# A change to a kernel

A Trainium2 kernel in raw Bass. Each change is traced through the code before it is run; then its result is given, and at the end why.

## The inputs

The reference program's inputs, by name, type and shape:

~~~text
x: float32 [32, 56, 56, 256]
L0_conv_dw_kernel: float32 [3, 3, 1, 256]
L0_conv_dw_bias: float32 [256]
L0_conv_pw_kernel: float32 [1, 1, 256, 256]
L0_conv_pw_bias: float32 [256]
L0_conv_gamma: float32 [256]
L0_conv_beta: float32 [256]
L0_conv_moving_mean: float32 [256]
L0_conv_moving_var: float32 [256]
L1_conv_w1: float32 [512, 512]
L1_conv_b1: float32 [512]
L1_conv_w2: float32 [512]
L1_conv_b2: float32 []
L1_conv_w_y: float32 [256]
~~~

## The kernel

This version passes the check below.

~~~python
import numpy as np
from contextlib import ExitStack
import concourse.bass as bass
from concourse import mybir
B, H, W, C = 32, 56, 56, 256
HID = 512
P = 128
CK = C // P
EPS = 1e-3
NB = 16
HALVES = B // NB
WI = P // NB
T = W // WI
COLS = W * NB
PADX = 2
RROW = (W + 2 * PADX) * NB
DROW = (W + 2) * NB
NROW = (W + 1) * NB
ROWS = HALVES * H
PAIRS = ROWS // 2
HPAIRS = H // 2
R_SLOTS, D_SLOTS, X_SLOTS, U_SLOTS, N_SLOTS = 6, 6, 2, 3, 2
XO_SLOTS, EO_SLOTS = 4, 4
PART_TILES = (4, 3)
CONV_AT = 0
ROW_AT = 21
HID_LAG = 6
FIRST_TICK = -20
TILES1 = ROWS * T
LAST_TICK = TILES1 - 1 + ROW_AT + HID_LAG + 3
CONV_TAPS = [(0, 0), (0, 1), (0, 2), (1, 0), (1, 2), (2, 0), (2, 1), (2, 2)]
RINGS = H // 2
Q = P // B
GROUPS = RINGS // Q
LEVELS = 8 * RINGS
STAGE_LEVELS = LEVELS // GROUPS
TILES = 1 + sum(STAGE_LEVELS * (GROUPS - s) for s in range(GROUPS))
WRAP_LEVEL = 6
PAD = 7
WIN = 7
HIST = PAD + LEVELS + 1
OUT_OF_RANGE = B * H * W
PRE_SLOTS, XT_SLOTS, OUT_SLOTS, BANKS, AHEAD = 6, 8, 4, 6, 4
X_BEHIND = 4
V_ROWS = 4
def ring_point(r, i):
    if i < 0 or i >= max(1, 8 * r):
        return None
    if r == 0:
        return H // 2, W // 2
    e, k = divmod(i, 2 * r)
    y, x = ((-r, -r + k), (-r + k, r), (r, r - k), (r - k, -r))[e]
    y, x = y + H // 2, x + W // 2
    return (y, x) if 0 <= y < H and 0 <= x < W else None
def live(level):
    return GROUPS - level // STAGE_LEVELS
def ring_of(g, q):
    return RINGS - Q + 1 - Q * g + q
def tile_sequence():
    seq = [(0, GROUPS)]
    for level in range(LEVELS):
        seq += [(level, g) for g in range(live(level) - 1, -1, -1)]
    return seq
SEQ = tile_sequence()
TILE_AT = {at: c for c, at in enumerate(SEQ)}
def held(c):
    level, g = SEQ[c]
    qs = [q for q in range(Q) if ring_of(g, q) >= 0 and ring_point(ring_of(g, q), level) is not None]
    assert qs and qs == list(range(qs[0], qs[-1] + 1))
    return qs[0], qs[-1] + 1
def groups_of(part, level):
    n = live(level)
    return (n // 2, n) if part == 0 else (0, n // 2)
def part_of(level, g):
    return 0 if g >= live(level) // 2 else 1
def coef_layout():
    at_in, at_own, o_in, o_own = {}, {}, 0, 0
    for level in range(LEVELS - 1):
        for part in range(2):
            g0, g1 = groups_of(part, level + 1)
            if g1 > g0:
                at_in[part, level], at_own[part, level] = o_in, o_own
                o_in += (g1 - g0 + 1) * WIN
                o_own += g1 - g0
    return at_in, at_own, o_in, o_own
AT_IN, AT_OWN, N_IN, N_OWN = coef_layout()
def wrap_of(level):
    r = (level + 2) // 8
    assert 8 * r == level + 2
    q = (r - 1) % Q
    g = (RINGS - Q + 1 + q - r) // Q
    assert ring_of(g, q) == r and g == live(level) - 1 and live(level + 1) == live(level)
    return g, q
def shape_tables():
    where = {ring_point(r, i): (r, i) for r in range(RINGS + 1) for i in range(max(1, 8 * r))
             if ring_point(r, i) is not None}
    assert len(where) == H * W
    img = np.arange(B)
    at_group = {ring_of(g, q): (g, q) for g in range(GROUPS + 1) for q in range(Q)}
    store_row = np.full((P, TILES), OUT_OF_RANGE, np.int32)
    for c, (level, g) in enumerate(SEQ):
        for q in range(*held(c)):
            y, x = ring_point(ring_of(g, q), level)
            store_row[B * q:B * (q + 1), c] = (img * H + y) * W + x
    wave_row = np.zeros((P, TILES1), np.int32)
    for h in range(HALVES):
        for y in range(H):
            for w in range(W):
                r, i = where[y, w]
                g, q = at_group[r]
                t, wl = divmod(w, WI)
                b16 = np.arange(NB)
                wave_row[wl * NB + b16, (h * H + y) * T + t] = TILE_AT[i, g] * P + q * B + 2 * b16 + h
    assert len(np.unique(wave_row)) == wave_row.size
    coef_in = np.zeros((P, N_IN), np.float32)
    coef_own = np.zeros((P, N_OWN), np.float32)
    wrap = np.zeros((P, 2, LEVELS // 8), np.float32)
    for level in range(LEVELS - 1):
        t = level + 1
        for r in range(1, RINGS + 1):
            if ring_point(r, t) is None:
                continue
            g, q = at_group[r]
            part = part_of(t, g)
            g0 = groups_of(part, t)[0]
            y, x = ring_point(r, t)
            near = [where[p] for p in ((y - 1, x), (y + 1, x), (y, x - 1), (y, x + 1)) if p in where]
            for r2, i2 in [p for p in near if p < (r, t)]:
                g2, q2 = at_group[r2]
                rows = slice(B * q2, B * (q2 + 1))
                if t == 8 * r - 1 and i2 == 0:
                    assert level % 8 == WRAP_LEVEL and wrap_of(level) == (g, q)
                    wrap[rows, 0 if r2 == r else 1, level // 8] = 1.0 / len(near)
                    continue
                d = t - i2
                if r2 == r:
                    assert d == 1
                    coef_own[rows, AT_OWN[part, level] + g - g0] = 1.0 / len(near)
                else:
                    assert r2 == r - 1 and 1 <= d <= WIN and g2 - g == (q == 0)
                    coef_in[rows, AT_IN[part, level] + (g2 - g0) * WIN + WIN - d] = 1.0 / len(near)
    part_i = np.arange(P)
    sel = np.zeros((P, V_ROWS + 2), np.float32)
    for i in range(V_ROWS):
        sel[:, i] = ((part_i < 3 * B) & (part_i % B == i)) | (part_i == 3 * B) | (part_i == 3 * B + 1)
    sel[:, V_ROWS] = part_i == 3 * B
    sel[:, V_ROWS + 1] = part_i == 3 * B + 1
    shift = np.zeros((P, 2, P), np.float32)
    shift[part_i[:P - B], 0, part_i[:P - B] + B] = 1.0
    shift[part_i[P - B:], 1, part_i[P - B:] - (P - B)] = 1.0
    return store_row, wave_row, coef_in, coef_own, wrap, sel, shift
TABLES = ("store_row", "wave_row", "coef_in", "coef_own", "wrap", "sel", "shift")
def pair_ops(k):
    return CK * len([ky for ky, kx in CONV_TAPS if 0 <= k % HPAIRS + ky - 1 < HPAIRS])
CONV_BEFORE = [sum(pair_ops(m) for m in range(k)) for k in range(PAIRS + 1)]
def conv_done_for(k_last):
    return CONV_BEFORE[k_last + 1]
def top_taps_done(k):
    return CONV_BEFORE[k] + (3 * CK if k % HPAIRS else 0)
def relu_needed(k, ky):
    return 2 * CK * (k + ky)
def row_at_tick(tick):
    R, n = divmod(tick - ROW_AT, T)
    return (R, n) if 0 <= R < ROWS else (None, n)
def build(nc, x, dwk, dwb, pwk, pwb, gamma, beta, mmean, mvar, w1, b1, w2, b2, wy,
          store_row, wave_row, coef_in, coef_own, wrap, sel, shift, s_pre, s_x, out):
    f32, f32r = mybir.dt.float32, mybir.dt.float32r
    bf16, i32 = mybir.dt.bfloat16, mybir.dt.int32
    ALU = mybir.AluOpType
    ACT = mybir.ActivationFunctionType
    AX = mybir.AxisListType
    ctx = ExitStack()
    with ctx:
        def sb(name, shape, dt=f32):
            return ctx.enter_context(nc.sbuf_tensor(name, shape, dt))
        def sem(name):
            return ctx.enter_context(nc.semaphore(name))
        relu_rows = sb("relu_rows", [P, R_SLOTS, CK, RROW])
        dw_rows = sb("dw_rows", [P, D_SLOTS, CK, DROW])
        near = sb("near", [P, N_SLOTS, CK, NROW])
        u_hi = sb("u_hi", [P, U_SLOTS, 2 * CK, HID], f32r)
        u_lo = sb("u_lo", [P, U_SLOTS, 2 * CK, HID], f32r)
        x_tok = sb("x_tok", [P, X_SLOTS, T * C])
        w_hi = sb("w_hi", [P, 2 * CK, HID], f32r)
        w_lo = sb("w_lo", [P, 2 * CK, HID], f32r)
        pw = sb("pw", [P, CK, C])
        ident = sb("ident", [P, P])
        xo = sb("xo", [P, XO_SLOTS, C])
        eo = sb("eo", [P, EO_SLOTS, HID])
        wave_idx = sb("wave_idx", [P, TILES1], i32)
        taps = sb("taps", [P, CK, 9])
        dwb_c = sb("dwb_c", [P, CK])
        bias_rows = sb("bias_rows", [P, C], bf16)
        pick = sb("pick", [P, P], bf16)
        v_rows = sb("v_rows", [P, HID])
        sel_sb = sb("sel_sb", [P, V_ROWS + 2])
        b2_col = sb("b2_col", [P, 1])
        psum = ctx.enter_context(nc.psum_tensor("psum", [P, 8, 512], f32))
        x_ps = psum[:, 0:2 * CK, :].rearrange("p (c a) n -> p c (a n)", c=CK)
        class Region:
            def __init__(self, flat, size):
                self.flat, self.size, self.at = flat, size, 0
            def take(self, size):
                a = self.flat[:, self.at:self.at + size]
                self.at += size
                assert self.at <= self.size
                return a
        in_relu = Region(relu_rows[:, :, :, :].rearrange("p a b c -> p (a b c)"), R_SLOTS * CK * RROW)
        coef_in_sb = in_relu.take(N_IN)
        coef_own_sb = in_relu.take(N_OWN)
        wrap_sb = in_relu.take(2 * (LEVELS // 8)).rearrange("p (k n) -> p k n", k=2)
        in_near = Region(near[:, :, :, :].rearrange("p a b c -> p (a b c)"), N_SLOTS * CK * NROW)
        hist = in_near.take((GROUPS + 1) * HIST).rearrange("p (g n) -> p g n", g=GROUPS + 1)
        shift_sb = in_near.take(2 * P).rearrange("p (k n) -> p k n", k=2)
        win = [in_near.take((GROUPS + 1) * WIN).rearrange("p (g n) -> p g n", n=WIN) for _ in range(2)]
        own = [in_near.take(3 * B) for _ in range(2)]
        inner = [in_near.take(3 * B + 1) for _ in range(2)]
        in_dw = Region(dw_rows[:, :, :, :].rearrange("p a b c -> p (a b c)"), D_SLOTS * CK * DROW)
        pre_t = in_dw.take(PRE_SLOTS * HID).rearrange("p (k n) -> p k n", k=PRE_SLOTS)
        x_t = in_dw.take(XT_SLOTS * C).rearrange("p (k n) -> p k n", k=XT_SLOTS)
        o_t = in_dw.take(OUT_SLOTS * C).rearrange("p (k n) -> p k n", k=OUT_SLOTS)
        store_idx = in_dw.take(TILES).bitcast(i32)
        w2_row = in_dw.take(HID)
        wy_row = in_dw.take(C)
        in_uhi = Region(u_hi[:, :, :, :].rearrange("p a b c -> p (a b c)"), U_SLOTS * 2 * CK * HID)
        v_sel = in_uhi.take(V_ROWS * HID).rearrange("p (k n) -> p k n", k=V_ROWS)
        s_rows = in_uhi.take(2 * P).rearrange("p (k n) -> p k n", k=2)
        su = Region(relu_rows[:, :, :, :].rearrange("p a b c -> p (a b c)"), R_SLOTS * CK * RROW)
        gam, bet, mme, mva, pwb_r, inv, cst, t0, t1 = (su.take(C) for _ in range(9))
        w1a = su.take(CK * HID).rearrange("p (k n) -> p k n", k=CK)
        w1b = su.take(CK * HID).rearrange("p (k n) -> p k n", k=CK)
        pw_t = su.take(CK * C).rearrange("p (k n) -> p k n", k=CK)
        cst_b = su.take(CK * P).rearrange("p (k n) -> p k n", k=CK)
        wy_b = su.take(CK * P).rearrange("p (k n) -> p k n", k=CK)
        wy_s = su.take(C)
        b1_r = su.take(HID)
        brow, brow2 = su.take(C), su.take(C)
        be = su.take(HID)
        tmp_r = u_hi[:, 0, 0:2, :]
        x_in = [sem(f"x_in{i}") for i in range(X_SLOTS)]
        wts_in = sem("wts_in")
        setup_pe, setup_v, setup_a, setup_p = sem("setup_pe"), sem("setup_v"), sem("setup_a"), sem("setup_p")
        x_transposed = sem("x_transposed")
        row_ready = sem("row_ready")
        centre_ready = sem("centre_ready")
        conv_step = sem("conv_step")
        near_step = sem("near_step")
        hi_ready = sem("hi_ready")
        lo_ready = sem("lo_ready")
        xp_ready = sem("xp_ready")
        xp_copied = sem("xp_copied")
        hid_ready = sem("hid_ready")
        hid_copied = sem("hid_copied")
        x_stored = [sem(f"x_stored{i}") for i in range(XO_SLOTS)]
        e_stored = [sem(f"e_stored{i}") for i in range(EO_SLOTS)]
        tabs_in = sem("tabs_in")
        rows_in = sem("rows_in")
        cleared = sem("cleared")
        pre_clear = sem("pre_clear")
        v_ready = sem("v_ready")
        pre_in = [sem(f"pre_in{i}") for i in range(PRE_SLOTS)]
        xt_in = [sem(f"xt_in{i}") for i in range(XT_SLOTS)]
        passed = sem("passed")
        pre_ready = sem("pre_ready")
        th_ready = sem("th_ready")
        y_ready = sem("y_ready")
        win_ready = sem("win_ready")
        in_ready = sem("in_ready")
        own_ready = sem("own_ready")
        s_turned = sem("s_turned")
        hi_row = sem("hi_row")
        s_ready = sem("s_ready")
        out_ready = sem("out_ready")
        tile_out = [sem(f"tile_out{i}") for i in range(OUT_SLOTS)]
        x_v = x.rearrange("b h (w t) c -> h b w (t c)", t=T)
        out_rows = out.rearrange("b h w c -> (b h w) c")
        def pair_rows(ring, k, c, col):
            return ring[:, 2 * (k % 3):2 * (k % 3) + 2, c, col:col + COLS]
        def near_slot(h, y):
            return near[:, (h * (H + 1) + y + 1) % N_SLOTS, :, :]
        def near_sum(R):
            return near_slot(R // H, R % H - 1)[:, :, NB:NB + COLS]
        def part_cols(part):
            a = sum(PART_TILES[:part]) * P
            return a, PART_TILES[part] * P
        block = ctx.enter_context(nc.Block())
        @block.sync
        def _(sp):
            bc = lambda a, n: a.partition_broadcast(P)
            loads = [
                (gam, bc(gamma, C)), (bet, bc(beta, C)), (mme, bc(mmean, C)), (mva, bc(mvar, C)),
                (pwb_r, bc(pwb, C)), (wy_s, bc(wy, C)), (b1_r, bc(b1, HID)), (b2_col[:, :], bc(b2, 1)),
                (pw[:, :, :], pwk.rearrange("a b (k p) n -> p (a b k) n", p=P)),
                (w1a, w1[0:C, :].rearrange("(k p) n -> p k n", p=P)),
                (w1b, w1[C:2 * C, :].rearrange("(k p) n -> p k n", p=P)),
                (wave_idx[:, :], wave_row), (sel_sb[:, :], sel),
            ]
            for dst, src in loads:
                sp.dma_start(dst, src).then_inc(wts_in, 16)
            for k in range(CK):
                sp.dma_start(taps[:, k, :], dwk.rearrange("a b o (k p) -> k p (a b o)", p=P)[k],
                             allow_slow_non_contiguous=True).then_inc(wts_in, 16)
            sp.dma_start(dwb_c[:, :], dwb.rearrange("(k p) -> p k", p=P),
                         allow_slow_non_contiguous=True).then_inc(wts_in, 16)
            for R in range(ROWS):
                if R >= X_SLOTS:
                    sp.wait_ge(x_transposed, CK * (R - X_SLOTS + 1))
                sp.dma_start(x_tok[:, R % X_SLOTS, :],
                             x_v[R % H, R // H:B:HALVES, :, :]).then_inc(x_in[R % X_SLOTS], 16)
            sp.wait_ge(conv_step, CONV_BEFORE[PAIRS])
            sp.dma_start(coef_in_sb, coef_in).then_inc(tabs_in, 16)
            sp.dma_start(coef_own_sb, coef_own).then_inc(tabs_in, 16)
            sp.dma_start(wrap_sb, wrap).then_inc(tabs_in, 16)
            sp.wait_ge(lo_ready, 4 * ROWS)
            sp.dma_start(shift_sb, shift).then_inc(tabs_in, 16)
            sp.wait_ge(xp_ready, TILES1)
            sp.dma_start(store_idx, store_row).then_inc(rows_in, 16)
            sp.dma_start(w2_row, w2.partition_broadcast(P)).then_inc(rows_in, 16)
            sp.dma_start(wy_row, wy.partition_broadcast(P)).then_inc(rows_in, 16)
            for i in range(XO_SLOTS):
                sp.wait_ge(x_stored[i], 16 * (TILES1 // XO_SLOTS))
            for i in range(EO_SLOTS):
                sp.wait_ge(e_stored[i], 16 * (TILES1 // EO_SLOTS))
            sp.wait_ge(pre_clear, 1)
            for n in range(TILES + X_BEHIND):
                c = n
                if c < TILES:
                    q0, q1 = held(c)
                    if c >= PRE_SLOTS:
                        sp.wait_ge(passed, c - PRE_SLOTS + 1)
                    sp.dma_start(pre_t[B * q0:B * q1, c % PRE_SLOTS, :],
                                 s_pre[c * P + B * q0:c * P + B * q1, :]).then_inc(pre_in[c % PRE_SLOTS], 16)
                c = n - X_BEHIND
                if c >= 0:
                    q0, q1 = held(c)
                    if c >= XT_SLOTS:
                        sp.wait_ge(out_ready, c - XT_SLOTS + 1)
                    sp.dma_start(x_t[B * q0:B * q1, c % XT_SLOTS, :],
                                 s_x[c * P + B * q0:c * P + B * q1, :]).then_inc(xt_in[c % XT_SLOTS], 16)
        @block.gpsimd
        def _(pool):
            pool.memset(ident[:, :], 0.0).then_inc(setup_p, 1)
            pool.memset(pick[:, :], 0.0)
            pool.memset(bias_rows[:, :], 0.0)
            pool.memset(dw_rows[:, :, :, :], 0.0).then_inc(setup_p, 1)
            pool.wait_ge(setup_p, 2)
            pool.affine_select(out=ident[:, :], in_=ident[:, :], compare_op=ALU.not_equal, fill=1.0,
                               base=0, pattern=[[-1, P]], channel_multiplier=1).then_inc(setup_p, 1)
            pool.wait_ge(setup_v, SETUP_V)
            pool.memset(relu_rows[:, :, :, :], 0.0).then_inc(setup_p, 1)
            for tick in range(FIRST_TICK, LAST_TICK + 1):
                n = tick - ROW_AT - 2
                if 0 <= n < TILES1:
                    pool.wait_ge(xp_copied, n + 1)
                    pool.indirect_dma_start(s_x, bass.IndirectOffsetOnAxis(wave_idx[:, n:n + 1], 0),
                                            xo[:, n % XO_SLOTS, :], None, bounds_check=TILES * P - 1,
                                            oob_is_err=False).then_inc(x_stored[n % XO_SLOTS], 16)
                n = tick - ROW_AT - HID_LAG - 2
                if 0 <= n < TILES1:
                    pool.wait_ge(hid_copied, n + 1)
                    pool.indirect_dma_start(s_pre, bass.IndirectOffsetOnAxis(wave_idx[:, n:n + 1], 0),
                                            eo[:, n % EO_SLOTS, :], None, bounds_check=TILES * P - 1,
                                            oob_is_err=False).then_inc(e_stored[n % EO_SLOTS], 16)
            pool.wait_ge(lo_ready, 4 * ROWS)
            pool.memset(hist, 0.0)
            for part in range(2):
                pool.memset(own[part], 0.0)
                last = pool.memset(inner[part], 0.0)
            last.then_inc(cleared, 1)
            pool.wait_ge(rows_in, 48)
            for c in range(TILES):
                pool.wait_ge(out_ready, c + 1)
                pool.indirect_dma_start(out_rows, bass.IndirectOffsetOnAxis(store_idx[:, c:c + 1], 0),
                                        o_t[:, c % OUT_SLOTS, :], None, bounds_check=OUT_OF_RANGE - 1,
                                        oob_is_err=False).then_inc(tile_out[c % OUT_SLOTS], 16)
            for i in range(OUT_SLOTS):
                pool.wait_ge(tile_out[i], 16 * len(range(i, TILES, OUT_SLOTS)))
        @block.scalar
        def _(act):
            act.wait_ge(setup_v, 1)
            act.activation(t1, t0, ACT.Sqrt).then_inc(setup_a, 1)
            act.wait_ge(setup_p, 4)
            for tick in range(FIRST_TICK, LAST_TICK + 1):
                n = tick - ROW_AT - HID_LAG - 1
                if 0 <= n < TILES1:
                    act.wait_ge(hid_ready, n + 1)
                    if n >= EO_SLOTS:
                        act.wait_ge(e_stored[n % EO_SLOTS], 16 * (n // EO_SLOTS))
                    act.activation(eo[:, n % EO_SLOTS, :], psum[:, 4 + n % 2, :], ACT.Copy).then_inc(hid_copied, 1)
                n = tick - ROW_AT - 1
                if 0 <= n < TILES1:
                    act.wait_ge(xp_ready, n + 1)
                    if n >= XO_SLOTS:
                        act.wait_ge(x_stored[n % XO_SLOTS], 16 * (n // XO_SLOTS))
                    act.activation(xo[:, n % XO_SLOTS, :], psum[:, 6 + n % 2, 0:C], ACT.Copy).then_inc(xp_copied, 1)
                R, n = row_at_tick(tick)
                if R is not None and n in (0, 3, 4, 5):
                    part, second = divmod((0, None, None, 1, 2, 3)[n], 2)
                    a, size = part_cols(part)
                    slot = (2 * R + part) % U_SLOTS
                    if second:
                        act.wait_ge(near_step, NEAR_DONE[R])
                        src = near_sum(R)[:, :, a:a + size]
                    else:
                        act.wait_ge(conv_step, conv_done_for(R // 2))
                        src = dw_rows[:, R % D_SLOTS, :, NB + a:NB + a + size]
                        back = 2 * R + part - U_SLOTS
                        if back >= 0:
                            act.wait_ge(hid_ready, back // 2 * T + (T if back % 2 else PART_TILES[0]))
                            act.wait_ge(lo_ready, 2 * back + 2)
                    act.activation(u_hi[:, slot, CK * second:CK * second + CK, 0:size], src,
                                   ACT.Copy).then_inc(hi_ready, 1)
                k, n = divmod(tick + 6, 2 * T)
                if n in (0, 2) and 0 <= k < PAIRS:
                    c = n // 2
                    act.wait_ge(row_ready, 2 * CK * (k + 1))
                    if k >= 3 and c == 0:
                        act.wait_ge(xp_ready, 2 * T * (k - 2))
                        act.wait_ge(lo_ready, 4 * 2 * (k - 2))
                    act.activation(pair_rows(dw_rows, k, c, NB), pair_rows(relu_rows, k, c, PADX * NB),
                                   ACT.Identity, bias=dwb_c[:, c:c + 1],
                                   scale=taps[:, c, 4:5]).then_inc(centre_ready, 1)
                r, n = divmod(tick + 19, T)
                if n in (0, 3) and 0 <= r < ROWS:
                    c = n // 3
                    act.wait_ge(x_transposed, CK * r + c + 1)
                    if r >= R_SLOTS and r % 2 == 0 and c == 0:
                        act.wait_ge(conv_step, top_taps_done(r // 2 - 2))
                    act.activation(relu_rows[:, r % R_SLOTS, c, PADX * NB:PADX * NB + COLS].rearrange(
                                       "p (w t b) -> p t b w", t=T, b=NB),
                                   x_ps[:, c, 0:COLS].rearrange("p (t b w) -> p t b w", b=NB, w=WI),
                                   ACT.Relu).then_inc(row_ready, 1)
            act.wait_ge(hid_ready, TILES1)
            for i in range(V_ROWS):
                last = act.activation(v_sel[:, i, :], v_rows[:, :], ACT.Copy, scale=sel_sb[:, i:i + 1])
            last.then_inc(v_ready, 1)
            for c in range(TILES):
                act.wait_ge(pre_ready, c + 1)
                act.activation(psum[:, c % BANKS, :], psum[:, c % BANKS, :], ACT.Tanh).then_inc(th_ready, 1)
                for part, level in HIGH_ROWS_AT.get(c, ()):
                    n = S_COUNT[part, level]
                    act.wait_ge(s_turned, n)
                    act.activation(s_rows[0:96, part, :], psum[0:96, BANKS + part, 0:P], ACT.Copy).then_inc(hi_row, 1)
        @block.vector
        def _(dve):
            done = [0]
            def link(ins):
                done[0] += 1
                ins.then_inc(setup_v, 1)
                dve.wait_ge(setup_v, done[0])
            dve.wait_ge(wts_in, 16 * N_W)
            link(dve.tensor_scalar(t0, mva, EPS, None, ALU.add))
            dve.wait_ge(setup_a, 1)
            link(dve.reciprocal(inv, t1))
            link(dve.tensor_tensor(inv, inv, t0, ALU.mult))
            link(dve.tensor_tensor(t1, t1, inv, ALU.add))
            link(dve.tensor_scalar(t1, t1, 0.5, None, ALU.mult))
            link(dve.reciprocal(inv, t1))
            link(dve.tensor_tensor(inv, inv, gam, ALU.mult))
            for k in range(CK):
                link(dve.tensor_tensor(pw[:, k, :], pw[:, k, :], inv, ALU.mult))
            link(dve.tensor_tensor(cst, pwb_r, mme, ALU.subtract))
            link(dve.tensor_tensor(cst, cst, inv, ALU.mult))
            link(dve.tensor_tensor(cst, cst, bet, ALU.add))
            dve.wait_ge(setup_p, 3)
            for p in (0, 32, 64):
                link(dve.memset(pick[p:p + 1, :], 1.0))
            assert done[0] == SETUP_CST
            dve.wait_ge(setup_pe, 1)
            link(dve.tensor_copy(pw_t[:, 0, :], psum[:, 1, 0:C]))
            link(dve.tensor_copy(pw_t[:, 1, :], psum[:, 1, C:2 * C]))
            link(dve.tensor_copy(cst_b, psum[:, 2, 0:C].rearrange("p (k n) -> p k n", k=CK)))
            link(dve.tensor_copy(wy_b, psum[:, 2, C:2 * C].rearrange("p (k n) -> p k n", k=CK)))
            assert done[0] == SETUP_T
            dve.wait_ge(setup_pe, 2)
            for k in range(CK):
                link(dve.tensor_copy(w_hi[:, k, :], psum[:, 2 + k, :]))
                link(dve.tensor_tensor(w_lo[:, k, :], psum[:, 2 + k, :], w_hi[:, k, :].bitcast(f32), ALU.subtract))
            for k in range(CK):
                link(dve.tensor_scalar(be, psum[:, 4 + k, :], 0.25, None, ALU.mult))
                link(dve.tensor_copy(w_hi[:, CK + k, :], be))
                link(dve.tensor_tensor(w_lo[:, CK + k, :], be, w_hi[:, CK + k, :].bitcast(f32), ALU.subtract))
            dve.wait_ge(setup_pe, 3)
            link(dve.tensor_tensor(be, b1_r, psum[:, 7, :], ALU.add))
            link(dve.tensor_copy(tmp_r[:, 0, :], psum[:, 6, :]))
            link(dve.tensor_copy(tmp_r[:, 1, :], be))
            v_hi, b_hi = tmp_r[:, 0, :].bitcast(f32), tmp_r[:, 1, :].bitcast(f32)
            for p in (0, 64):
                link(dve.tensor_copy(v_rows[p:p + 32, :], v_hi[p:p + 32, :]))
            link(dve.tensor_tensor(v_rows[32:64, :], psum[32:64, 6, :], v_hi[32:64, :], ALU.subtract))
            link(dve.tensor_tensor(be, be, b_hi, ALU.subtract))
            link(dve.tensor_scalar(v_rows[96:128, :], b_hi[96:128, :], sel_sb[96:128, V_ROWS:V_ROWS + 1],
                                   None, ALU.mult))
            link(dve.scalar_tensor_tensor(out=v_rows[96:128, :], in0=be[96:128, :],
                                          scalar=sel_sb[96:128, V_ROWS + 1:V_ROWS + 2], in1=v_rows[96:128, :],
                                          op0=ALU.mult, op1=ALU.add))
            link(dve.tensor_copy(brow, cst))
            for i, p in enumerate((0, 32, 64)):
                link(dve.tensor_copy(bias_rows[p:p + 1, :], brow[p:p + 1, :]))
                if i < 2:
                    for p2 in (0, 32, 64)[i + 1:]:
                        link(dve.tensor_copy(bias_rows[p2:p2 + 1, :], brow[p2:p2 + 1, :]))
                        link(dve.tensor_tensor(brow2[p2:p2 + 1, :], brow[p2:p2 + 1, :],
                                               bias_rows[p2:p2 + 1, :], ALU.subtract))
                        link(dve.tensor_copy(brow[p2:p2 + 1, :], brow2[p2:p2 + 1, :]))
            assert done[0] == SETUP_V
            near_ops = 0
            for tick in range(FIRST_TICK, LAST_TICK + 1):
                k, n = divmod(tick - CONV_AT, 2 * T)
                if 0 <= k < PAIRS:
                    total = pair_ops(k)
                    used = [tap for tap in CONV_TAPS if 0 <= k % HPAIRS + tap[0] - 1 < HPAIRS]
                    for i in range(total * n // (2 * T), total * (n + 1) // (2 * T)):
                        (ky, kx), c = used[i // CK], i % CK
                        dst = pair_rows(dw_rows, k, c, NB)
                        if i < CK:
                            dve.wait_ge(centre_ready, CK * k + c + 1)
                        else:
                            dve.wait_ge(conv_step, CONV_BEFORE[k] + i - CK + 1)
                        if c == 0 and (i == 0 or used[i // CK - 1][0] != ky):
                            dve.wait_ge(row_ready, relu_needed(k, ky))
                        dve.scalar_tensor_tensor(out=dst, in0=pair_rows(relu_rows, k + ky - 1, c, 2 * kx * NB),
                                                 scalar=taps[:, c, 3 * ky + kx:3 * ky + kx + 1], in1=dst,
                                                 op0=ALU.mult, op1=ALU.add).then_inc(conv_step, 1)
                R, n = row_at_tick(tick)
                if R is None:
                    continue
                h, y = divmod(R, H)
                if n == 0 and y < H - 1:
                    if R:
                        dve.wait_ge(lo_ready, 4 * R)
                    dve.wait_ge(conv_step, conv_done_for((R + 1) // 2))
                    dve.tensor_tensor(near_slot(h, y), dw_rows[:, R % D_SLOTS, :, 0:NROW],
                                      dw_rows[:, (R + 1) % D_SLOTS, :, NB:NB + NROW], ALU.add).then_inc(near_step, 1)
                    near_ops += 1
                if n == 1:
                    dve.wait_ge(near_step, near_ops)
                    if y == 0:
                        a = dw_rows[:, R % D_SLOTS, :, 2 * NB:2 * NB + COLS]
                    else:
                        a = near_slot(h, y - 1)[:, :, NB:NB + COLS]
                    if y == H - 1:
                        b = dw_rows[:, R % D_SLOTS, :, 0:COLS]
                    else:
                        b = near_slot(h, y)[:, :, 0:COLS]
                    dve.tensor_tensor(near_sum(R), a, b, ALU.add).then_inc(near_step, 1)
                    near_ops += 1
                if n == 2:
                    dve.wait_ge(near_step, near_ops)
                    full = near_sum(R)
                    if y in (0, H - 1):
                        dve.tensor_scalar(full, full, 4.0 / 3.0, None, ALU.mult).then_inc(near_step, 1)
                        near_ops += 1
                        dve.wait_ge(near_step, near_ops)
                    ends = full.rearrange("p c (w b) -> p c w b", b=NB)[:, :, 0:W:W - 1, :]
                    dve.tensor_scalar(ends, ends, 1.5 if y in (0, H - 1) else 4.0 / 3.0, None,
                                      ALU.mult).then_inc(near_step, 1)
                    near_ops += 1
                    assert near_ops == NEAR_DONE[R]
                if n >= 3:
                    part, second = divmod(n - 3, 2)
                    a, size = part_cols(part)
                    slot = (2 * R + part) % U_SLOTS
                    if second:
                        src = near_sum(R)[:, :, a:a + size]
                    else:
                        src = dw_rows[:, R % D_SLOTS, :, NB + a:NB + a + size]
                    dve.wait_ge(hi_ready, 4 * R + n - 2)
                    at = CK * second
                    dve.tensor_tensor(u_lo[:, slot, at:at + CK, 0:size], src,
                                      u_hi[:, slot, at:at + CK, 0:size].bitcast(f32),
                                      ALU.subtract).then_inc(lo_ready, 1)
            dve.wait_ge(xp_ready, TILES1)
            for i in range(PRE_SLOTS):
                last = dve.memset(pre_t[:, i, :], 0.0)
            last.then_inc(pre_clear, 1)
            dve.wait_ge(hid_ready, TILES1)
            for part in range(2):
                dve.memset(s_rows[0:96, part, :].bitcast(f32), 0.0)
                last = dve.memset(s_rows[96:128, part, :].bitcast(f32), 1.0)
            last.then_inc(s_ready, 1)
            dve.wait_ge(tabs_in, 64)
            dve.wait_ge(rows_in, 48)
            dve.wait_ge(cleared, 1)
            def y_of(c):
                level, g = SEQ[c]
                return hist[:, g, PAD + level:PAD + level + 1]
            def dot(c):
                dve.wait_ge(th_ready, c + 1)
                bank = psum[:, c % BANKS, :]
                dve.tensor_tensor_reduce(out=bank, in0=bank, in1=w2_row, scale=1.0, scalar=b2_col[:, 0:1],
                                         op0=ALU.mult, op1=ALU.add, accum_out=y_of(c)).then_inc(y_ready, 1)
            def finish(c):
                dve.wait_ge(y_ready, c + 1)
                dve.wait_ge(xt_in[c % XT_SLOTS], 16 * (c // XT_SLOTS + 1))
                if c >= OUT_SLOTS:
                    dve.wait_ge(tile_out[c % OUT_SLOTS], 16 * (c // OUT_SLOTS))
                dve.scalar_tensor_tensor(out=o_t[:, c % OUT_SLOTS, :], in0=wy_row, scalar=y_of(c),
                                         in1=x_t[:, c % XT_SLOTS, :], op0=ALU.mult,
                                         op1=ALU.add).then_inc(out_ready, 1)
            own_ops, in_ops = 0, 0
            def blocks(ap, i, n):
                return ap[:, 0:3 * B].rearrange("p (k n) -> p k n", k=3)[:, :, i:i + n]
            def thrice(ap, n):
                return ap.rearrange("p (o n) -> p o n", o=1).broadcast_to([P, 3, n])
            def neighbours(part, level, c):
                nonlocal own_ops, in_ops
                g0, g1 = groups_of(part, level + 1)
                n = g1 - g0
                at_in, at_own = AT_IN[part, level], AT_OWN[part, level]
                dve.wait_ge(y_ready, c + 1)
                dve.tensor_tensor(win[part][:, 0:n + 1, :], hist[:, g0:g1 + 1, level + 1:level + 1 + WIN],
                                  coef_in_sb[:, at_in:at_in + (n + 1) * WIN].rearrange("p (g w) -> p g w", w=WIN),
                                  ALU.mult).then_inc(win_ready, 1)
                dve.tensor_tensor(blocks(own[part], 0, n),
                                  thrice(hist[:, g0:g1, PAD + level:PAD + level + 1].rearrange("p g o -> p (g o)"), n),
                                  thrice(coef_own_sb[:, at_own:at_own + n], n), ALU.mult).then_inc(own_ready, 1)
                own_ops += 1
                dve.wait_ge(win_ready, S_COUNT[part, level])
                dve.tensor_reduce(blocks(inner[part], 0, n + 1),
                                  win[part][:, 0:n + 1, :].rearrange("p (o g) w -> p o g w", o=1).broadcast_to(
                                      [P, 3, n + 1, WIN]), axis=AX.X, op=ALU.add).then_inc(in_ready, 1)
                in_ops += 1
                if level % 8 == WRAP_LEVEL:
                    g, q = wrap_of(level)
                    if part_of(level + 1, g) == part:
                        body = level // 8
                        dve.wait_ge(own_ready, own_ops)
                        dve.scalar_tensor_tensor(out=blocks(own[part], g - g0, 1),
                                                 in0=thrice(hist[:, g, PAD:PAD + 1], 1),
                                                 scalar=wrap_sb[:, 0, body:body + 1],
                                                 in1=blocks(own[part], g - g0, 1), op0=ALU.mult,
                                                 op1=ALU.add).then_inc(own_ready, 1)
                        own_ops += 1
                        s = g if q else g + 1
                        dve.wait_ge(in_ready, in_ops)
                        dve.scalar_tensor_tensor(out=blocks(inner[part], s - g0, 1),
                                                 in0=thrice(hist[:, s, PAD:PAD + 1], 1),
                                                 scalar=wrap_sb[:, 1, body:body + 1],
                                                 in1=blocks(inner[part], s - g0, 1), op0=ALU.mult,
                                                 op1=ALU.add).then_inc(in_ready, 1)
                        in_ops += 1
                assert (own_ops, in_ops) == SUMS_DONE[part, level]
            def sum_rows(part, level):
                turned = psum[:, BANKS + part, 0:P]
                n = S_COUNT[part, level]
                dve.wait_ge(hi_row, n)
                dve.tensor_tensor(s_rows[64:96, part, :], turned[64:96, :],
                                  s_rows[64:96, part, :].bitcast(f32), ALU.subtract).then_inc(s_ready, 1)
            for c in range(TILES):
                dot(c)
                if c:
                    finish(c - 1)
                for part, level in SUM_ROWS_AT.get(c, ()):
                    sum_rows(part, level)
                for part, level in NEIGHBOURS_AT.get(c, ()):
                    neighbours(part, level, c)
                for part, level in SUM_ROWS_NOW.get(c, ()):
                    sum_rows(part, level)
            finish(TILES - 1)
        @block.tensor
        def _(pe):
            pe.wait_ge(setup_v, SETUP_CST)
            for k in range(CK):
                for m in range(CK):
                    pe.transpose(psum[:, 1, C * m + P * k:C * m + P * (k + 1)], pw[:, k, P * m:P * (m + 1)], ident[:, :])
            for k in range(CK):
                pe.transpose(psum[:, 2, P * k:P * (k + 1)], cst[:, P * k:P * (k + 1)], ident[:, :])
                last = pe.transpose(psum[:, 2, C + P * k:C + P * (k + 1)], wy_s[:, P * k:P * (k + 1)], ident[:, :])
            last.then_inc(setup_pe, 1)
            pe.wait_ge(setup_v, SETUP_T)
            for bank, rhs in ((2, w1a), (4, w1b)):
                for k in range(CK):
                    for m in range(CK):
                        last = pe.matmul(psum[:, bank + k, :], pw_t[:, m, P * k:P * (k + 1)], rhs[:, m, :],
                                         start=m == 0, stop=m == CK - 1)
            last.then_inc(setup_pe, 1)
            for m in range(CK):
                pe.matmul(psum[:, 6, :], wy_b[:, m, :], w1b[:, m, :], start=m == 0, stop=m == CK - 1)
            for rhs in (w1a, w1b):
                for m in range(CK):
                    last = pe.matmul(psum[:, 7, :], cst_b[:, m, :], rhs[:, m, :], start=rhs is w1a and m == 0,
                                     stop=rhs is w1b and m == CK - 1)
            last.then_inc(setup_pe, 1)
            pe.wait_ge(setup_v, SETUP_V)
            for tick in range(FIRST_TICK, LAST_TICK + 1):
                r, n = divmod(tick + 20, T)
                if n in (0, 3) and 0 <= r < ROWS:
                    c = n // 3
                    if c == 0:
                        pe.wait_ge(x_in[r % X_SLOTS], 16 * (r // X_SLOTS + 1))
                    if r:
                        pe.wait_ge(row_ready, CK * (r - 1) + c + 1)
                    for t in range(T):
                        last = pe.transpose(x_ps[:, c, P * t:P * (t + 1)],
                                            x_tok[:, r % X_SLOTS, t * C + c * P:t * C + (c + 1) * P], ident[:, :])
                    last.then_inc(x_transposed, 1)
                n = tick - ROW_AT
                if 0 <= n < TILES1:
                    R, t = divmod(n, T)
                    pe.wait_ge(conv_step, conv_done_for(R // 2))
                    if n >= 2:
                        pe.wait_ge(xp_copied, n - 1)
                    bank = psum[:, 6 + n % 2, 0:C]
                    pe.matmul(bank, pick[:, :], bias_rows[:, :], start=True, stop=False)
                    for c in range(CK):
                        last = pe.matmul(bank, dw_rows[:, R % D_SLOTS, c, NB + P * t:NB + P * (t + 1)], pw[:, c, :],
                                         start=False, stop=c == CK - 1)
                    last.then_inc(xp_ready, 1)
                n = tick - ROW_AT - HID_LAG
                if 0 <= n < TILES1:
                    R, t = divmod(n, T)
                    part = 0 if t < PART_TILES[0] else 1
                    slot = (2 * R + part) % U_SLOTS
                    at = P * (t - PART_TILES[0] * part)
                    pe.wait_ge(lo_ready, 4 * R + 2 * part + 2)
                    if n >= 2:
                        pe.wait_ge(hid_copied, n - 1)
                    bank = psum[:, 4 + n % 2, :]
                    for k in range(2 * CK):
                        hi, lo = u_hi[:, slot, k, at:at + P], u_lo[:, slot, k, at:at + P]
                        pe.matmul(bank, hi, w_hi[:, k, :], start=k == 0, stop=False)
                        pe.matmul(bank, hi, w_lo[:, k, :], start=False, stop=False)
                        last = pe.matmul(bank, lo, w_hi[:, k, :], start=False, stop=k == 2 * CK - 1)
                    last.then_inc(hid_ready, 1)
            pe.wait_ge(hid_copied, TILES1)
            pe.wait_ge(xp_copied, TILES1)
            def hand_over(c):
                pe.wait_ge(pre_in[c % PRE_SLOTS], 16 * (c // PRE_SLOTS + 1))
                if c >= BANKS:
                    pe.wait_ge(y_ready, c - BANKS + 1)
                pe.matmul(psum[:, c % BANKS, :], ident[:, :], pre_t[:, c % PRE_SLOTS, :], start=True,
                          stop=False).then_inc(passed, 1)
            def add_sums(c):
                level, g = SEQ[c]
                part = part_of(level, g) if c else 0
                row = g - groups_of(part, level)[0] if c else 0
                if level and c:
                    pe.wait_ge(s_ready, 1 + S_COUNT[part, level - 1])
                pe.matmul(psum[:, c % BANKS, :], s_rows[:, part, :], v_sel[:, row, :], start=False,
                          stop=True).then_inc(pre_ready, 1)
            def turn(part, level):
                a, b = own[part], inner[part]
                t = psum[0:96, BANKS + part, 0:P]
                own_n, in_n = SUMS_DONE[part, level]
                pe.wait_ge(own_ready, own_n)
                pe.wait_ge(in_ready, in_n)
                pe.matmul(t, a, ident[:, :], start=True, stop=False)
                pe.matmul(t, b[:, 0:3 * B], shift_sb[:, 0, :], start=False, stop=False)
                pe.matmul(t, b[:, 1:3 * B + 1], shift_sb[:, 1, :], start=False, stop=True).then_inc(s_turned, 1)
            pe.wait_ge(s_ready, 1)
            pe.wait_ge(v_ready, 1)
            pe.wait_ge(tabs_in, 64)
            pe.wait_ge(cleared, 1)
            for c in range(AHEAD):
                hand_over(c)
            for c in range(TILES):
                if c + AHEAD < TILES:
                    hand_over(c + AHEAD)
                add_sums(c)
                for part, level in TURN_AT.get(c, ()):
                    turn(part, level)
def sums_order():
    neighbours, turns, high, rows_late, rows_now, count, done = {}, {}, {}, {}, {}, {}, {}
    own_n = in_n = n = 0
    order = []
    for level in range(LEVELS - 1):
        for part in range(2):
            g0, g1 = groups_of(part, level + 1)
            if g1 == g0:
                continue
            last = TILE_AT[level, g0]
            use = TILE_AT[level + 1, g1 - 1]
            order.append((last, part, level, use))
    for last, part, level, use in sorted(order):
        n += 1
        count[part, level] = n
        own_n, in_n = own_n + 1, in_n + 1
        if level % 8 == WRAP_LEVEL and part_of(level + 1, wrap_of(level)[0]) == part:
            own_n, in_n = own_n + 1, in_n + 1
        done[part, level] = own_n, in_n
        neighbours.setdefault(last, []).append((part, level))
        turns.setdefault(min(last + 2, use - 1), []).append((part, level))
        late = min(last + 1, use - 1)
        high.setdefault(min(last + 2, use - 1), []).append((part, level))
        (rows_now if late == last else rows_late).setdefault(late, []).append((part, level))
    return neighbours, turns, high, rows_late, rows_now, count, done
NEIGHBOURS_AT, TURN_AT, HIGH_ROWS_AT, SUM_ROWS_AT, SUM_ROWS_NOW, S_COUNT, SUMS_DONE = sums_order()
NEAR_DONE = [sum(2 + (y < H - 1) + (y in (0, H - 1)) for y in (r % H for r in range(R + 1))) for R in range(ROWS)]
N_W = 16
SETUP_CST = 1 + 6 + CK + 3 + 3
SETUP_T = SETUP_CST + 4
SETUP_V = SETUP_T + 2 * CK + 3 * CK + 3 + 2 + 1 + 1 + 2 + 1 + (1 + 6) + (1 + 3) + 1
_INPUTS = ["x", "L0_conv_dw_kernel", "L0_conv_dw_bias", "L0_conv_pw_kernel", "L0_conv_pw_bias",
           "L0_conv_gamma", "L0_conv_beta", "L0_conv_moving_mean", "L0_conv_moving_var",
           "L1_conv_w1", "L1_conv_b1", "L1_conv_w2", "L1_conv_b2", "L1_conv_w_y"]
def kernel(**inputs):
    import concourse.bacc as bacc
    from concourse.bass_utils import run_bass_kernel_spmd
    nc = bacc.Bacc("TRN2", target_bir_lowering=False, num_devices=1)
    arrays, aps = {}, []
    named = [(n, np.ascontiguousarray(inputs[n])) for n in _INPUTS]
    named = [(n, a.reshape(1) if a.ndim == 0 else a) for n, a in named]
    named += list(zip(TABLES, shape_tables()))
    for n, a in named:
        arrays[n] = a
        aps.append(nc.dram_tensor(n, a.shape, mybir.dt.from_np(a.dtype), kind="ExternalInput").ap())
    s_pre = nc.dram_tensor("s_pre", (TILES * P, HID), mybir.dt.float32, kind="Internal").ap()
    s_x = nc.dram_tensor("s_x", (TILES * P, C), mybir.dt.float32, kind="Internal").ap()
    out = nc.dram_tensor("out", (B, H, W, C), mybir.dt.float32, kind="ExternalOutput").ap()
    build(nc, *aps, s_pre, s_x, out)
    r = run_bass_kernel_spmd(nc, [arrays], core_ids=[0])
    return r.results[0]["out"]
~~~

## The check

Each version is built for the chip and then run in the instruction-level simulator with its race detector on. The run must end, and the outputs must be finite and agree with the reference within bounds. A version can fail by a data race, a semaphore race, a deadlock, NaN or inf, wrong values, a read of memory that it has not written, or a refusal by the build. The simulator fills memory that was never written with NaN and refuses most reads of bytes that still belong to an earlier tile.

## Change 1, to the kernel above

~~~diff
--- before.py
+++ after.py
@@ -22,6 +22,7 @@
 R_SLOTS, D_SLOTS, X_SLOTS, U_SLOTS, N_SLOTS = 6, 6, 2, 3, 2
 XO_SLOTS, EO_SLOTS = 4, 4
 PART_TILES = (4, 3)
+XP_BANKS = 4
 CONV_AT = 0
 ROW_AT = 21
 HID_LAG = 6
@@ -190,8 +191,7 @@
         wave_idx = sb("wave_idx", [P, TILES1], i32)
         taps = sb("taps", [P, CK, 9])
         dwb_c = sb("dwb_c", [P, CK])
-        bias_rows = sb("bias_rows", [P, C], bf16)
-        pick = sb("pick", [P, P], bf16)
+        bias_all = sb("bias_all", [P, C])
         v_rows = sb("v_rows", [P, HID])
         sel_sb = sb("sel_sb", [P, V_ROWS + 2])
         b2_col = sb("b2_col", [P, 1])
@@ -234,7 +234,6 @@
         wy_b = su.take(CK * P).rearrange("p (k n) -> p k n", k=CK)
         wy_s = su.take(C)
         b1_r = su.take(HID)
-        brow, brow2 = su.take(C), su.take(C)
         be = su.take(HID)
         tmp_r = u_hi[:, 0, 0:2, :]
         x_in = [sem(f"x_in{i}") for i in range(X_SLOTS)]
@@ -247,6 +246,7 @@
         near_step = sem("near_step")
         hi_ready = sem("hi_ready")
         lo_ready = sem("lo_ready")
+        xp_filled = sem("xp_filled")
         xp_ready = sem("xp_ready")
         xp_copied = sem("xp_copied")
         hid_ready = sem("hid_ready")
@@ -280,6 +280,9 @@
             return near[:, (h * (H + 1) + y + 1) % N_SLOTS, :, :]
         def near_sum(R):
             return near_slot(R // H, R % H - 1)[:, :, NB:NB + COLS]
+        def xp_bank(n):
+            at = C * (n // 2 % 2)
+            return psum[:, 6 + n % 2, at:at + C]
         def part_cols(part):
             a = sum(PART_TILES[:part]) * P
             return a, PART_TILES[part] * P
@@ -340,8 +343,6 @@
         @block.gpsimd
         def _(pool):
             pool.memset(ident[:, :], 0.0).then_inc(setup_p, 1)
-            pool.memset(pick[:, :], 0.0)
-            pool.memset(bias_rows[:, :], 0.0)
             pool.memset(dw_rows[:, :, :, :], 0.0).then_inc(setup_p, 1)
             pool.wait_ge(setup_p, 2)
             pool.affine_select(out=ident[:, :], in_=ident[:, :], compare_op=ALU.not_equal, fill=1.0,
@@ -380,6 +381,9 @@
             act.wait_ge(setup_v, 1)
             act.activation(t1, t0, ACT.Sqrt).then_inc(setup_a, 1)
             act.wait_ge(setup_p, 4)
+            act.wait_ge(setup_v, SETUP_V)
+            for n in range(XP_BANKS):
+                act.activation(xp_bank(n), bias_all[:, :], ACT.Copy).then_inc(xp_filled, 1)
             for tick in range(FIRST_TICK, LAST_TICK + 1):
                 n = tick - ROW_AT - HID_LAG - 1
                 if 0 <= n < TILES1:
@@ -392,7 +396,10 @@
                     act.wait_ge(xp_ready, n + 1)
                     if n >= XO_SLOTS:
                         act.wait_ge(x_stored[n % XO_SLOTS], 16 * (n // XO_SLOTS))
-                    act.activation(xo[:, n % XO_SLOTS, :], psum[:, 6 + n % 2, 0:C], ACT.Copy).then_inc(xp_copied, 1)
+                    act.activation(xo[:, n % XO_SLOTS, :], xp_bank(n), ACT.Copy).then_inc(xp_copied, 1)
+                    if 1 <= n <= TILES1 - XP_BANKS:
+                        act.wait_ge(xp_copied, n)
+                        act.activation(xp_bank(n - 1), bias_all[:, :], ACT.Copy).then_inc(xp_filled, 1)
                 R, n = row_at_tick(tick)
                 if R is not None and n in (0, 3, 4, 5):
                     part, second = divmod((0, None, None, 1, 2, 3)[n], 2)
@@ -462,9 +469,7 @@
             link(dve.tensor_tensor(cst, pwb_r, mme, ALU.subtract))
             link(dve.tensor_tensor(cst, cst, inv, ALU.mult))
             link(dve.tensor_tensor(cst, cst, bet, ALU.add))
-            dve.wait_ge(setup_p, 3)
-            for p in (0, 32, 64):
-                link(dve.memset(pick[p:p + 1, :], 1.0))
+            link(dve.tensor_copy(bias_all[:, :], cst))
             assert done[0] == SETUP_CST
             dve.wait_ge(setup_pe, 1)
             link(dve.tensor_copy(pw_t[:, 0, :], psum[:, 1, 0:C]))
@@ -494,15 +499,6 @@
             link(dve.scalar_tensor_tensor(out=v_rows[96:128, :], in0=be[96:128, :],
                                           scalar=sel_sb[96:128, V_ROWS + 1:V_ROWS + 2], in1=v_rows[96:128, :],
                                           op0=ALU.mult, op1=ALU.add))
-            link(dve.tensor_copy(brow, cst))
-            for i, p in enumerate((0, 32, 64)):
-                link(dve.tensor_copy(bias_rows[p:p + 1, :], brow[p:p + 1, :]))
-                if i < 2:
-                    for p2 in (0, 32, 64)[i + 1:]:
-                        link(dve.tensor_copy(bias_rows[p2:p2 + 1, :], brow[p2:p2 + 1, :]))
-                        link(dve.tensor_tensor(brow2[p2:p2 + 1, :], brow[p2:p2 + 1, :],
-                                               bias_rows[p2:p2 + 1, :], ALU.subtract))
-                        link(dve.tensor_copy(brow[p2:p2 + 1, :], brow2[p2:p2 + 1, :]))
             assert done[0] == SETUP_V
             near_ops = 0
             for tick in range(FIRST_TICK, LAST_TICK + 1):
@@ -660,6 +656,7 @@
             finish(TILES - 1)
         @block.tensor
         def _(pe):
+            pe.wait_ge(setup_p, 3)
             pe.wait_ge(setup_v, SETUP_CST)
             for k in range(CK):
                 for m in range(CK):
@@ -699,13 +696,11 @@
                 if 0 <= n < TILES1:
                     R, t = divmod(n, T)
                     pe.wait_ge(conv_step, conv_done_for(R // 2))
-                    if n >= 2:
-                        pe.wait_ge(xp_copied, n - 1)
-                    bank = psum[:, 6 + n % 2, 0:C]
-                    pe.matmul(bank, pick[:, :], bias_rows[:, :], start=True, stop=False)
+                    pe.wait_ge(xp_filled, n + 1)
+                    bank = xp_bank(n)
                     for c in range(CK):
                         last = pe.matmul(bank, dw_rows[:, R % D_SLOTS, c, NB + P * t:NB + P * (t + 1)], pw[:, c, :],
-                                         start=False, stop=c == CK - 1)
+                                         start=False, stop=c == CK - 1, skip_group_check=True)
                     last.then_inc(xp_ready, 1)
                 n = tick - ROW_AT - HID_LAG
                 if 0 <= n < TILES1:
@@ -788,9 +783,9 @@
 NEIGHBOURS_AT, TURN_AT, HIGH_ROWS_AT, SUM_ROWS_AT, SUM_ROWS_NOW, S_COUNT, SUMS_DONE = sums_order()
 NEAR_DONE = [sum(2 + (y < H - 1) + (y in (0, H - 1)) for y in (r % H for r in range(R + 1))) for R in range(ROWS)]
 N_W = 16
-SETUP_CST = 1 + 6 + CK + 3 + 3
+SETUP_CST = 1 + 6 + CK + 3 + 1
 SETUP_T = SETUP_CST + 4
-SETUP_V = SETUP_T + 2 * CK + 3 * CK + 3 + 2 + 1 + 1 + 2 + 1 + (1 + 6) + (1 + 3) + 1
+SETUP_V = SETUP_T + 2 * CK + 3 * CK + 3 + 2 + 1 + 1 + 2
 _INPUTS = ["x", "L0_conv_dw_kernel", "L0_conv_dw_bias", "L0_conv_pw_kernel", "L0_conv_pw_bias",
            "L0_conv_gamma", "L0_conv_beta", "L0_conv_moving_mean", "L0_conv_moving_var",
            "L1_conv_w1", "L1_conv_b1", "L1_conv_w2", "L1_conv_b2", "L1_conv_w_y"]
~~~

### Trace

1. The hunks, in order.
- `XP_BANKS = 4`: a new constant.
- `bias_rows` and `pick` (bf16) go; `bias_all` [128, 256] fp32 arrives, 1 KiB per partition.
- `brow`, `brow2` go from region `su`; `be` moves down by 512 elements.
- New semaphore `xp_filled`.
- `xp_bank(n)`: bank `6 + n % 2`, columns `C * (n // 2 % 2)` onward, 256 wide.
- Pool loses two memsets that carried no increment.
- ScalarE waits `setup_v >= SETUP_V`, then copies `bias_all` into `xp_bank(0..3)`.
- ScalarE evacuates `xp_bank(n)`, then refills `xp_bank(n - 1)` after `xp_copied >= n`.
- VectorE loses `wait_ge(setup_p, 3)` and three `pick` memsets, gains the copy into `bias_all`.
- VectorE loses the `brow` block.
- TensorE gains `wait_ge(setup_p, 3)`.
- TensorE waits `xp_filled >= n + 1` instead of `xp_copied >= n - 1`; the `start=True` bias matmul goes; the rest carry `start=False, skip_group_check=True`.
- `SETUP_CST` and `SETUP_V` are recounted.

2. Setup counts. Links up to `SETUP_CST`: 1 (`t0`), 6 (reciprocal to `gam`), 2 (`pw`), 3 (`cst`), 1 (`bias_all`) = 13, and 1 + 6 + 2 + 3 + 1 = 13. `SETUP_T` = 17. After it: 4 + 6 + 3 + 2 + 1 + 1 + 2 = 19 links, counted as two per k, three per k, `be`/`tmp_r` three, two `v_rows` copies, one subtract, one `be` subtract, two on partitions 96:128. The removed block held 1 + 7 + 4 + 1 = 13 links, exactly the terms dropped. Both asserts hold at 13 and 36.

3. Removed waits. `dve.wait_ge(setup_p, 3)` ordered `ident` before the transposes by way of `setup_v`. TensorE now waits `setup_p >= 3` itself. The third increment comes from `affine_select`, which follows `pool.wait_ge(setup_p, 2)`, so the value 3 has one source and also covers the `dw_rows` memset. Does VectorE still need it? Its writes to `tmp_r` and `w_hi` follow `setup_pe`, which follows TensorE's new wait, and its first `dw_rows` access follows `centre_ready`, behind ScalarE's `setup_p >= 4`. Nothing is lost here.

4. `bias_all` and `be`. `bias_all` is written in full by link 13 from `cst`, which all 128 partitions hold through the broadcast loads. ScalarE reads it after `setup_v >= 36`. It is a tensor of its own, so Pool's memset of `relu_rows` does not touch it. `be` now follows `b1_r` directly and is written by `tensor_scalar` before any read. A ScalarE fp32 write into PSUM is a 4-byte write, which the engine allows.

5. First fills against setup. Setup matmuls write `psum[:, 6, :]` and `psum[:, 7, :]`, then increment `setup_pe` to 3. VectorE reads bank 7 (`be, b1_r, psum[:, 7, :]`) and bank 6 (twice) in links before 36. The four fills follow `setup_v >= 36`, so they come after those reads.

6. Do `start=False` matmuls add onto the seed? The Trainium skill, "PSUM — Partial Sum Buffer", states that ScalarE writes leave the written-bits alone and that a matmul without the first flag adds where the bit is set. The setup matmuls clear banks 6 and 7 with `start`, then write all 512 columns on 128 partitions, which sets every bit. In the tick loop the other PSUM writers are the transposes into `x_ps` (banks 0 to 3) and the hidden matmuls (`4 + n % 2`). No `start=True` reaches banks 6 or 7 until `turn`, which is behind `pe.wait_ge(xp_copied, TILES1)`. The bits stay set, so each tile gives bias plus product.

7. Counting `xp_filled`. T = 7, ROWS = 112, TILES1 = 784. Regions: n = 0 is bank 6 columns 0:256, n = 1 bank 7 0:256, n = 2 bank 6 256:512, n = 3 bank 7 256:512, period 4. The refill at step n is increment number 4 + n and seeds `xp_bank(n - 1)`, the region of tile n + 3. Tile m waits for m + 1; for m = n + 3 that is n + 4, the right increment. Tile 4 needs 5, given at step 1 into bank 6 0:256. Tile 400 needs 401, given at step 397. Tile 783 needs 784, given at step 780 = `TILES1 - XP_BANKS`. All increments come from ScalarE. The refill waits `xp_copied >= n`, the evacuation of tile n - 1, so it does not overwrite unread data. By address every access is ordered, and tile m depends only on ScalarE step m - 3, an earlier tick, so no cycle forms.

8. Is the order also complete by bank? The same skill page states that two engines on one bank and quadrant at once collide, even at disjoint columns, and that guarding must go by bank. All these accesses span 128 partitions.
Before the change, tile n waited `xp_copied >= n - 1`, the evacuation of tile n - 2, the previous user of that bank. That wait is gone.
Tile 2 writes bank 6 columns 256:512. Its waits are `conv_step >= conv_done_for(0)`, the same value that tile 0 needed since R = 0, and `xp_filled >= 3`, met by the initial fills. ScalarE's evacuation of tile 0 reads bank 6 columns 0:256 after `xp_ready >= 1` only.

9. Does any other TensorE wait order tile 2 after that read? Tile 0 is at tick 21, tile 2 at tick 23; ScalarE evacuates tile 0 at its tick 22. At tick 22 TensorE has `divmod(42, 7)` = (6, 0) and waits `row_ready >= 11`. That is the relu of r = 5, c = 0, issued at ScalarE tick 16 (`divmod(35, 7)` = (5, 0)), well before tick 22. At tick 23, `divmod(43, 7)` has n = 1, so no transpose and no wait. The hidden matmuls start at tick 27. So nothing orders TensorE's write of bank 6 for tile 2 against ScalarE's read of bank 6 for tile 0. Both become free once tile 0 completes.

10. The refills. At step 1 ScalarE writes `xp_bank(0)`, bank 6 0:256, having waited `xp_ready >= 2`. Tile 2's matmuls into bank 6 256:512 increment `xp_ready` to 3, which ScalarE has not waited for. That is a ScalarE write against a TensorE write in one bank, unordered. In a middle trip, tile 400 (bank 6, 0:256) waits only for step 397, while ScalarE's step 398 reads tile 398 in bank 6 256:512 and step 399 refills it. A smaller case sits at the start: tile 0 waits `xp_filled >= 1` while fill 2 also writes bank 6; this may be closed by TensorE's earlier `row_ready` waits, since the relus follow the fills on ScalarE's in-order queue.

11. Remaining places. The second phase uses banks 6 and 7 after `xp_copied >= 784`; the last refill, at step 780, precedes the last evacuations on the same queue. SBUF use changes by 1024 − 512 − 256 = +256 bytes per partition. The meaning of `skip_group_check` lies outside the printed lines, and the verdict does not rest on it.

12. Weighing. Counts, seeding, written-bits and address-level order all hold, so deadlock and wrong sums by logic are not expected. The missing bank-level order of steps 8 to 10 exists on every schedule, first at tile 2 against ScalarE's accesses to tile 0's half of bank 6. The forecast is a PSUM bank conflict reported as a data race; a pass would follow only if the detector judged by bytes alone.

Verdict before the run: it fails with a data race (chance of passing: 22 in 100).

### Result

The version failed with a data race.

~~~text
PsumBankConflict: PSUM bank conflict (core 0): Activation READ(psum) and the earlier PE WRITE(psum) both use PSUM bank 6, partitions 0-31, and nothing orders them: the earlier instruction is PE instruction #119 and engine Activation is only synchronized with PE instructions through #108.
Prior Instruction I-37045 :  PE Matmult out=[dt.float32@psum_set+3328:[[4096, 128], [1, 256]]] in=[dt.float32@pw_set+256:[[512, 128], [1, 256]], dt.float32@dw_rows_set+1200:[[11136, 128], [1, 128]]] start_tensor_calc=False stop_tensor_calc=True tile_size=(128, 128) tile_position=(0, 0)  update:S[xp_ready]++1
Current Instruction I-13809 : ACT Activation wait:S[xp_ready]>=1 out=[dt.float32@xo_set:[[1024, 128], [1, 256]]] in=[dt.float32@psum_set+3072:[[4096, 128], [1, 256]], 0, 1, 0] func=ActivationFunctionType.Copy  update:S[xp_copied]++1
~~~

## Trying a fix

Steps 8 and 9 already found this. ScalarE's read at psum offset 3072 is tile 0's half of bank 6, behind `xp_ready>=1`; PE #119 writes offset 3328, tile 2's half, and ScalarE is synchronized with PE only through #108. Giving each tile a whole bank also closes step 10's refills.

~~~diff
--- before.py
+++ after.py
@@ -23,5 +23,5 @@
 XO_SLOTS, EO_SLOTS = 4, 4
 PART_TILES = (4, 3)
-XP_BANKS = 4
+XP_BANKS = 2
 CONV_AT = 0
 ROW_AT = 21
@@ -282,6 +282,5 @@
             return near_slot(R // H, R % H - 1)[:, :, NB:NB + COLS]
         def xp_bank(n):
-            at = C * (n // 2 % 2)
-            return psum[:, 6 + n % 2, at:at + C]
+            return psum[:, 6 + n % 2, 0:C]
         def part_cols(part):
             a = sum(PART_TILES[:part]) * P
~~~

Refill number n + 2, given at step n, now seeds tile n + 1, which waits for exactly that count, so evacuation, refill and matmuls of a bank form one chain. The last refill, at step 782, brings the count to 784. Tile n + 1 waits for ScalarE's step n in the same tick, whose waits reach only earlier TensorE work, so no cycle forms. What remains is the risk that the seed is not added as step 6 expects, which the first fault may have hidden. Chance of passing: 87 in 100.

The patched version passed the check.

The pass confirms that one region per bank orders TensorE against ScalarE and that the seeded sums come out right; the patched version was not run on a chip. The patch cures the fault and keeps the seeding. It gives up the two spare regions: tile n + 1 now waits for a refill that stands behind tile n's evacuation, so those matmuls no longer overlap that read. The printed code shows no other place to mend.

## Why change 1 failed

The rule stands in the message and in the Trainium skill, "PSUM — Partial Sum Buffer": two engines may not use one bank and quadrant at once, even at disjoint columns. On a chip an overlap raises a collision error and can corrupt the read.

The original's `pe.wait_ge(xp_copied, n - 1)` protected these lines: it held tile n behind the evacuation of tile n − 2, its bank's previous user.

The trace in hindsight. The forecast was right. Step 8 decided it by finding that the dropped `xp_copied >= n - 1` wait was the bank-level guard, and step 9 showed that the `row_ready >= 11` wait does not replace it.

The result settles step 12's doubt: for two engines in one PSUM bank and quadrant the detector judges by bank, not by bytes alone. Step 11 left `skip_group_check` to unprinted code; the build accepted it. Step 10's refill conflict was not reported in the failing run. Its start case, tile 0 against fill 2, was left open, but the code closes it: before tile 0 TensorE waits on `row_ready` for relus that stand behind all four fills on ScalarE's in-order queue. The patched version makes only fills 0 and 1, one for each bank, so the case does not arise there. Its pass also bears out step 6, that the matmuls add onto the seed.

To carry over. When a change packs two tiles into one PSUM bank or swaps the wait in front of a matmul, trace the first trips and check that every ScalarE or VectorE access to that bank and quadrant, not only to the matmul's own columns, is ordered either before or after the matmul. Initial fills can satisfy the count before any evacuation has run.
